# A change to a kernel

A Trainium2 kernel in raw Bass. Each change is traced through the code before it is run; then its result is given, and at the end why.

## The inputs

From the reference program:

~~~python
kernel_name = 'mk_gnn_resnorm_d2_gnn_r8_e627a1'
~~~

The reference program's inputs, by name, type and shape:

~~~text
x: float32 [6250, 64]
src: int32 [206250]
dst: int32 [206250]
edge_attr_64: float32 [206250, 64]
edge_type_4: int32 [206250]
L0_gnn_W1_w: float32 [64, 64]
L0_gnn_W1_b: float32 [64]
L0_gnn_W2_w: float32 [64, 64]
L0_gnn_W2_b: float32 [64]
L0_gnn_W_att_w: float32 [64, 64]
L0_gnn_W_att_b: float32 [64]
L0_gnn_a: float32 [128, 1]
L1_gnn_W_fc: float32 [64, 64]
L1_gnn_W_fcr: float32 [64, 64]
L1_gnn_loop_W: float32 [64, 64]
~~~

## The kernel

This version passes the check below. Parts that the changes do not touch are left out, as marked.

~~~python
import concourse.bass as bass
from concourse import mybir
from contextlib import ExitStack
P = 128
D = 64
N = 6250
E = 206250
TPC = 4
CH = TPC * P
NCH = -(-E // (2 * CH))
HT = NCH * TPC
HALF = HT * P
T = 2 * HT
SPC = 2 * TPC
NT = -(-N // P)
NPAD = NT * P
ACCW = NPAD + P
GT = 7
SHIFT = GT * P
NG = NT // GT
PAIRS = -(-GT // 2)
XW = D + 2
BIG = float(2.0 ** 100)
NW = 32
META = 12
STEP = 12
UNROLL = 8
HEAD = 2 * UNROLL
NZ = 8
BLK = -(-T // P)
AIDED = [k for k in range(2 * NZ - 1, NCH - 2, NZ)]
HW = P // 2
WIDE = 2 * UNROLL
SECOND = [k for k in range(WIDE, NCH - 2, WIDE)]
RPS = P // WIDE
def lagged(m, u, lag):
    d = u - lag
    return m * UNROLL + d, d % 4, m * (UNROLL // 4) + d // 4, d % 2, m * (UNROLL // 2) + d // 2
def ring(m, u, lag):
    d = u - lag
    return d % NZ, m * (UNROLL // NZ) + d // NZ
def pair(m, u, lag):
    d = u - lag
    return d // 2 % 4, m * (UNROLL // 8) + d // 8, d % 2 * CH
def live(m, k):
    return not isinstance(m, int) or 0 <= k < NCH
def late(m, count):
    return not isinstance(m, int) or count > 0
def run_steps(eng, lags, step, ahead=0, body=UNROLL):
    total = NCH + lags
    loops = (NCH - HEAD - ahead) // body
    per = body // UNROLL
    for s in range(HEAD):
        step(s // UNROLL, s % UNROLL)
    with eng.Fori(HEAD // UNROLL, HEAD // UNROLL + loops * per, per) as m:
        for b in range(per):
            for u in range(UNROLL):
                if per == 1:
                    step(m, u)
                else:
                    step(m + b, u, b)
    for s in range(HEAD + loops * body, total):
        step(s // UNROLL, s % UNROLL)
def edge_loads(m, k):
    if not isinstance(m, int):
        return 2
    left = min(max(E - HALF - k // 2 * 2 * CH, 0), 2 * CH)
    return 1 + (left >= P) + (left % P > 0)
def whole_slots(m, k):
    return [s for s in range(SPC) if s % 2 == 0 or not isinstance(m, int) or HALF + k * CH + s // 2 * P < E]
assert HEAD + (NCH - HEAD) // UNROLL * UNROLL <= (E - HALF) // CH
def aided(k):
    return k in AIDED
class Chain:
    def __init__(self, eng, sem, base=0):
        self.eng, self.sem, self.base, self.n = eng, sem, base, 0
    def __call__(self, ins):
        ins.then_inc(self.sem, 1)
        self.n += 1
        self.eng.wait_ge(self.sem, self.base + self.n)
def gnn_kernel(nc, x, src, dst, edge_attr, edge_type, W1, b1, W2, b2, Watt, batt, a, Wfc, Wfcr, loopW, out):
    f32, i32, u32, bf16 = mybir.dt.float32, mybir.dt.int32, mybir.dt.uint32, mybir.dt.bfloat16
    ALU, ACT, AX = mybir.AluOpType, mybir.ActivationFunctionType, mybir.AxisListType
    ds = bass.ds
    xtab = nc.dram_tensor("xtab", (NPAD, XW), f32).ap()
    htab = nc.dram_tensor("htab", (NPAD, D), f32).ap()
    negd = nc.dram_tensor("negd", (2 * HALF,), bf16).ap()
    sdd = nc.dram_tensor("sdd", (NPAD,), f32).ap()
    ctx = ExitStack()
    with ctx:
        def sb(name, shape, dt=f32):
            return ctx.enter_context(nc.sbuf_tensor(name, shape, dt))
        def sem(name):
            return ctx.enter_context(nc.semaphore(name))
# ... lines 95 to 110 left out
        iota = sb("iota", [P, P])
        iota_i = sb("iota_i", [P, P], i32)
        ones = sb("ones", [1, P])
        tiny = sb("tiny", [P, 1])
# ... lines 115 to 121 left out
        loopS = sb("loopS", [D, D])
        wl = sb("wl", [D, 8 * D + 1 + 2])
        wW1 = wl[:, 0:D]
        wW2, wWfc, wWfcr = (wl[:, i * D:(i + 2) * D] for i in (1, 3, 5))
        wAtt = wl[:, 7 * D:8 * D + 1]
        wa = wl[:, 8 * D + 1:8 * D + 3]
        bndM = sb("bndM", [P, 2])
        cont = sb("cont", [P, 1], bf16)
        join = sb("join", [P, 8])
        landed = sb("landed", [P, XW])
        src_row = sb("src_row", [1, P], i32)
        landed_act = sb("landed_act", [P, XW])
        src_act = sb("src_act", [1, HW], i32)
        zring = sb("zring", [P, NZ * SPC * XW])
        NF = 10560 - 4 * SPC * XW
        arena = sb("arena", [P, NF])
        at = [0]
        def carve(n, dt=f32):
            w = n if dt in (f32, i32, u32) else -(-n // 2)
            ap = arena[:, at[0]:at[0] + w]
            at[0] += w
            assert at[0] <= NF
            return ap if dt == f32 else ap.bitcast(dt)
        relb = sb("relb", [P, SPC])
        z = [zring[:, i * SPC * XW:(i + 1) * SPC * XW] for i in range(NZ)]
        z0 = [t.rearrange("p (s c) -> p s c", c=XW) for t in z]
        z1 = [t[:, 0:SPC * D].rearrange("p (s c) -> p s c", c=D) for t in z]
        neg = [sb(f"neg{i}", [P, 2 * CH + 1], bf16) for i in range(4)]
        M = [carve(CH) for _ in range(2)]
# ... lines 151 to 175 left out
        def carve1(n):
            ap = big[:, at1[0]:at1[0] + n]
            at1[0] += n
            assert at1[0] <= ACCW
            return ap
# ... lines 181 to 185 left out
        Y = carve1(CH)
        V = [carve1(SPC * P).rearrange("p (s c) -> p s c", c=P) for _ in range(2)]
# ... lines 188 to 198 left out
        XG = 25
# ... lines 200 to 205 left out
        ps = ctx.enter_context(nc.psum_tensor("ps", [P, 8 * 512], f32))
        def bank(i, a=0, b=512):
            return ps[:, i * 512 + a:i * 512 + b]
# ... lines 209 to 241 left out
        layers = []
        both_layers = (
            *(f"neg_loaded_{i}" for i in range(4)), *(f"z_loaded_{i}" for i in range(NZ)),
            "fwd_done", "max_done", "drop_ready", "bnd_done", "fac_product", "fac_ready",
            "onehot_ready", "sum_done", "acc_done", "aligned", "n_product", "sum_ready", "rows_done",
            "dve_epi", "centred", "squared", "var_ready", "std_ready", "join_product", "join_part", "join_done", "join_ready", "join_exp", "rows_low", "rows_high", "act_rows")
        own = (("xn_ready", "prodT", "prodTs", "w2_product", "x1_ready", "x1_kept", "x1T", "x1Ts", "h_product", "hl_product",
                "h_ready", "hl_ready", "h_stored", "layer_done"),
               ("den_out", "share_ready", "mean_ready", "root_ready", "last_rows"))
        for L in range(2):
            layers.append({n: sem(f"{n}{L}") for n in both_layers + own[L]})
            layers[L]["aided_so_far"] = L * len(AIDED)
            layers[L]["second_so_far"] = L * len(SECOND)
        s_rows_kept = sem("rows_kept")
        s_row_list = sem("row_list")
        s_act_kept = sem("act_rows_kept")
        s_act_list = sem("act_row_list")
        s_sdst_edge = sem("sdst_of_edges")
        s_score = sem("scores_ready")
        s_score_spread = sem("scores_spread")
        s_score_turned = sem("scores_turned")
        s_max_turned = sem("maxima_turned")
        s_exponent = sem("exponents_ready")
        s_exp = sem("exp_ready")
        s_score_part = sem("score_parts_done")
        s_edge_loaded = [sem(f"edge_loaded_{i}") for i in range(4)]
        s_edge_turned = sem("edges_turned")
        s_edge_out = sem("edges_turned_out")
        s_eh_turned = sem("eh_turned")
        s_eh_by_edge = sem("eh_by_edge")
        s_below_max = sem("below_maximum")
        s_exp_turned = sem("exp_turned")
        s_exp_by_edge = sem("exp_by_edge")
        s_exp_out = sem("exp_by_edge_out")
        s_sum_h_eh = sem("h_plus_eh")
        s_values = sem("values_ready")
        s_out = sem("out_stored")
        s_root = sem("root_plus_bias")
        NCONST = 22
        s_apart = sem("apart")
        def apart(eng):
            eng.sem_inc(s_apart, 1)
        block = ctx.enter_context(nc.Block())
        def v3(t):
            return t.rearrange("p (t c) -> p t c", c=D)
        def spread(t):
            return t.unsqueeze(2).to_broadcast([P, GT, D])
        def chunk_meta(eng, k, count):
            _, got = nc.values_load_multi_w_load_instructions(
                meta[0:1, ds(k * META, count)], engines=[eng.engine], min_val=0, max_val=N,
                skip_runtime_bounds_check_because="dst values, N for padding, or a difference of two")
            return got
        def step_meta(eng, m, u, lo, hi):
            _, got = nc.values_load_multi_w_load_instructions(
                by_step[0:1, ds((m * UNROLL + u) * STEP + lo, hi - lo)], engines=[eng.engine], min_val=0, max_val=N,
                skip_runtime_bounds_check_because="dst values, N for padding, or a difference of two")
            return got
        def table(t, k):
            return t[:, ds(k * SPC, SPC)]
        @block.sync
        def _(sp):
            def tiles_of(rows_, arr, done):
                whole = E // P // P * P
                nb, rest = whole // P, E // P - whole
                sp.dma_start(rows_[:, 0:nb, :], arr[0:whole * P].rearrange("(b q j) -> q b j", q=P, j=P)).then_inc(done, 16)
                sp.dma_start(rows_[0:rest, nb, :],
                             arr[whole * P:(whole + rest) * P].rearrange("(q j) -> q j", j=P)).then_inc(done, 16)
                sp.dma_start(rows_[rest:rest + 1, nb, 0:E % P],
                             arr[(whole + rest) * P:E].rearrange("(q j) -> q j", q=1)).then_inc(done, 16)
# ... lines 311 to 314 left out
            for lo, hi in ((0, full // 16 * 16), (full // 16 * 16, full)):
                sp.dma_start(xp[lo:hi, :, :], x[lo * NT:hi * NT, :].rearrange("(p t) c -> p t c", t=NT)).then_inc(s_xp, 16)
            sp.dma_start(xp[full:full + 1, 0:N - full * NT, :],
                         x[full * NT:N, :].rearrange("(p t) c -> p t c", p=1)).then_inc(s_xp, 16)
# ... lines 319 to 321 left out
            for i, lo in enumerate(range(0, NT, XG)):
                hi = min(lo + XG, NT)
                sp.wait_ge(s_xpart, 1 + i)
                sp.wait_ge(s_xtb, 1 + i)
                sp.dma_start(xtab.rearrange("(p t) c -> p t c", p=P)[:, lo:hi, :], xtb[:, lo:hi, :]).then_inc(s_xtd, 16)
            sp.wait_ge(s_const, 4)
            EP = T
            full = E // EP
            for lo, hi in ((0, full // 16 * 16), (full // 16 * 16, full)):
                sp.dma_start(drow[lo:hi, 1:EP + 1],
                             dst[lo * EP:hi * EP].rearrange("(p e) -> p e", e=EP)).then_inc(s_drow, 16)
            sp.dma_start(drow[full:full + 1, 1:E - full * EP + 1],
                         dst[full * EP:E].rearrange("(p e) -> p e", p=1)).then_inc(s_drow, 16)
            last = dst[0:(P - 1) * EP].rearrange("(p e) -> p e", e=EP)[:, EP - 1:EP]
            with nc.allow_non_contiguous_dma(reason="one element per partition"):
                sp.dma_start(drow[1:113, 0:1], last[0:112, :]).then_inc(s_drow, 16)
                sp.dma_start(drow[113:P, 0:1], last[112:P - 1, :]).then_inc(s_drow, 16)
# ... lines 339 to 341 left out
            sp.dma_start(sdd.rearrange("(p t) -> p t", p=P), sd_nodes[:, :]).then_inc(s_sdd, 16)
            sp.wait_ge(s_sdd, 16)
            sp.wait_ge(s_xpart, 2)
            sp.dma_start(sdst[:, 0:NPAD], sdd.rearrange("(o n) -> o n", o=1).to_broadcast([P, NPAD])).then_inc(s_sdl, 16)
            sp.wait_ge(s_negs, 1)
            sp.dma_start(negd.rearrange("(p e) -> p e", p=P), negs).then_inc(s_negd, 16)
            sp.wait_ge(s_negd, 16)
            sp.dma_start(cont[:, :], negd[HALF:HALF + 1].rearrange("(a b) -> a b", b=1).to_broadcast([P, 1])).then_inc(s_cont, 16)
            def list_rows(L, i):
                first = HALF + AIDED[0] * CH + 3 * P
                sp.dma_start(src_row[:, :],
                             src[ds(i * (NZ * CH) + first, P)].rearrange("(a e) -> a e", a=1)).then_inc(s_row_list, 16)
            def fetch_rows(L, tab, w, i):
                sp.wait_ge(s_row_list, (L["aided_so_far"] + i) * 16 + 16)
                for half, done in enumerate(("rows_low", "rows_high")):
                    if not isinstance(i, int):
                        sp.wait_ge(s_rows_kept, 2 * (L["aided_so_far"] + i) + half - 1)
                    apart(sp)
                    for lo in range(half * HW, (half + 1) * HW, 8):
                        _, at_ = nc.values_load_multi_w_load_instructions(
                            src_row[0:1, lo:lo + 8], engines=[sp.engine], min_val=0, max_val=N - 1,
                            skip_runtime_bounds_check_because="src holds node numbers")
                        for p in range(8):
                            sp.dma_start(landed[lo + p:lo + p + 1, 0:w], tab[ds(at_[p], 1), :]).then_inc(L[done], 16)
            def help_gather(L, tab, w):
                list_rows(L, 0)
                fetch_rows(L, tab, w, 0)
                with sp.Fori(1, len(AIDED)) as i:
                    list_rows(L, i)
                    fetch_rows(L, tab, w, i)
            sp.wait_ge(s_xtd, 32)
            help_gather(layers[0], xtab, XW)
            with sp.Fori(0, NG) as g:
                sp.wait_ge(layers[0]["h_ready"], g + 1)
                sp.dma_start(htab[ds(g * (GT * P), GT * P), :].rearrange("(t p) c -> p t c", p=P),
                             hs[:, ds(g * GT, GT), :]).then_inc(layers[0]["h_stored"], 16)
            sp.wait_ge(layers[0]["h_stored"], 16 * NG)
            help_gather(layers[1], htab, D)
            for g in range(NG):
                if g < NG - 1:
                    sp.wait_ge(layers[1]["rows_done"], g + 1)
                else:
                    sp.wait_ge(layers[1]["last_rows"], 1)
                full = min(GT, (N - g * GT * P) // P)
                sp.dma_start(out[g * GT * P:(g * GT + full) * P, :].rearrange("(t p) c -> p t c", p=P),
                             hs[:, g * GT:g * GT + full, :]).then_inc(s_out, 16)
# ... lines 388 to 391 left out
        def _(g):
# ... lines 393 to 401 left out
            g.iota(iota_i[:, :], pattern=[[1, P]], base=0, channel_multiplier=0).then_inc(s_const, 1)
            for t, value in ((ones[:, :], 1.0), (zring.rearrange("p (s c) -> p s c", c=XW)[:, :, D:D + 1], 1.0), (zero[:, :], 0.0), (tiny[:, :], 1e-30), (WRd[:, :], 0.0), (bndM[:, :], -BIG), (neg[0][:, 2 * CH:2 * CH + 1], 0.0),
                             (neg[1][:, 2 * CH:2 * CH + 1], 0.0), (neg[2][:, 2 * CH:2 * CH + 1], 0.0), (neg[3][:, 2 * CH:2 * CH + 1], 0.0), (W1b[:, :], 0.0), (xs[:, NT - 1, :], 0.0),
                             (W2d[:, :], 0.0), (WHd[:, :], 0.0), (WLd[:, :], 0.0)):
                g.memset(t, value).then_inc(s_const, 1)
            g.memset(xtb[:, :, D:D + 1], 1.0).then_inc(s_xones, 1)
            g.memset(by_step[:, :], 0).then_inc(s_const, 1)
            def gather(L, first, last, tab, zz, w, freed):
                for k in range(first, last):
                    if k >= NZ:
                        g.wait_ge(freed, k - NZ + 1)
                    for s in whole_slots(k // UNROLL, k)[:SPC - aided(k)]:
                        if k in SECOND and s == SPC - 2:
                            continue
                        rows_ = min(E - (HALF + k * CH + s // 2 * P), P) if s % 2 else P
                        g.indirect_dma_start(zz[k % NZ][0:rows_, s, 0:w], None, tab[:, :],
                                             bass.IndirectOffsetOnAxis(ap=srcT[0:rows_, k * SPC + s:k * SPC + s + 1], axis=0)
                                             ).then_inc(L[f"z_loaded_{k % NZ}"], 32 if k in SECOND and s == 0 else 16)
            g.wait_ge(s_srcT, 1)
            gather(layers[0], 0, NZ, x, z0, D, layers[0]["sum_done"])
            g.wait_ge(s_xtd, 32)
            gather(layers[0], NZ, NCH, xtab, z0, XW, layers[0]["sum_done"])
            L = layers[0]
            g.wait_ge(s_root, 1)
            for t in range(NG):
                if t >= 2:
                    g.wait_ge(L["centred"], t - 1)
                g.wait_ge(L["xn_ready"], t + 1)
                g.tensor_tensor(v3(summed[t % 2]), hs[:, t * GT:(t + 1) * GT, :], v3(share[t % 2]), ALU.add).then_inc(L["sum_ready"], 1)
            g.wait_ge(L["h_stored"], 16 * NG)
            gather(layers[1], 0, NCH, htab, z1, D, s_sum_h_eh)
            L = layers[1]
            for t in range(NG + 2):
# ... lines 435 to 448 left out
        def _(act):
# ... lines 450 to 459 left out
            for lo in range(0, NT, XG):
                hi = min(lo + XG, NT)
                act.activation(xtb[:, lo:hi, 0:D], xp[:, lo:hi, :], ACT.Copy).then_inc(s_xpart, 1)
            full = (NT - 1) * P
            act.dma_start(xs[:, 0:NT - 1, :], x[0:full, :].rearrange("(t p) c -> p t c", p=P)).then_inc(s_x, 16)
            act.dma_start(xs[0:N - full, NT - 1, :], x[full:N, :]).then_inc(s_x, 16)
            act.wait_ge(s_xtb, 2)
            act.activation(acc[:, :], zero[:, :].to_broadcast([P, ACCW + 2 * SHIFT]), ACT.Copy).then_inc(s_clear, 1)
            def exp_fac(L, m, u, lag):
                k, s4, n4, _, _ = lagged(m, u, lag)
                if live(m, k):
                    act.wait_ge(L["fac_product"], k + 1)
                    if late(m, n4):
                        act.wait_ge(L["acc_done"], (k - 3) * SPC)
                    act.activation(fac[:, 2 * s4:2 * s4 + 2], bank(7, 0, 2), ACT.Exp,
                                   scale=-1.0).then_inc(L["fac_ready"], 1)
            def load_flags(L, m, u, lag):
                k, _, _, _, _ = lagged(m, u, lag)
                p4, n8, off = pair(m, u, lag)
                if live(m, k) and not off:
                    if late(m, n8):
                        act.wait_ge(L["max_done"], k - 6)
                    for h in range(2):
                        part = negd[ds(h * HALF + k * CH, 2 * CH)].rearrange("(a e) -> a e", a=1)
                        act.dma_start(neg[p4][h * D:(h + 1) * D, 0:2 * CH], part.to_broadcast([D, 2 * CH])).then_inc(L[f"neg_loaded_{p4}"], 16)
            def load_edges(m, u, lag):
                load_flags(layers[1], m, u, lag)
                k, _, n4, _, _ = lagged(m, u, lag)
                if not live(m, k) or (u - lag) % 2:
                    return
                p2 = (u - lag) // 2 % 2
                if late(m, n4):
                    act.wait_ge(s_edge_turned, k - 2)
                by_half = ed_pair[p2].rearrange("p (i h c) -> p i h c", i=2 * TPC, h=2)
                for h in range(2):
                    left = E - HALF - k * CH if h and isinstance(m, int) else 2 * CH
                    whole, rest = min(max(left, 0), 2 * CH) // P, min(max(left, 0), 2 * CH) % P
                    if whole:
                        act.dma_start(by_half[:, 0:whole, h, :], edge_attr[ds(h * HALF + k * CH, whole * P), :].rearrange(
                            "(i p) c -> p i c", p=P)).then_inc(s_edge_loaded[p2], 16)
                    if rest:
                        act.dma_start(by_half[0:rest, whole, h, :], edge_attr[E - rest:E, :]).then_inc(s_edge_loaded[p2], 16)
            def keep_rows(L, m, u, zz, w, freed):
                for lag, half, done in ((-2, 0, "rows_low"), (1, 1, "rows_high")):
                    k, _, _, _, _ = lagged(m, u, lag)
                    if (u - lag) % NZ == NZ - 1 and (not isinstance(m, int) or aided(k)):
                        i = m - 1 if half == 0 else m - 2
                        act.wait_ge(L[done], (i + 1) * (16 * HW))
                        act.wait_ge(freed, k - NZ + 1)
                        act.activation(zz[NZ - 1][half * HW:(half + 1) * HW, SPC - 1, 0:w], landed[half * HW:(half + 1) * HW, 0:w],
                                       ACT.Copy).then_inc(s_rows_kept, 1)
            def list_act(k, half):
                act.dma_start(src_act[:, :], src[ds(k * CH + 3 * P + half * HW, HW)].rearrange("(a e) -> a e", a=1)).then_inc(s_act_list, 16)
            def keep_act(L, m, u, b, zz, w, freed):
                k = m * UNROLL + u
                if u == 0 and (b == 0 if not isinstance(m, int) else k in SECOND):
                    act.wait_ge(L["act_rows"], m * (8 * P))
                    act.wait_ge(freed, k - NZ + 1)
                    act.activation(zz[0][:, SPC - 2, 0:w], landed_act[:, 0:w], ACT.Copy).then_inc(s_act_kept, 2)
            def fetch_act(L, m, u, b, tab, w):
                b = m % 2 if isinstance(m, int) else b
                k = (m - b + 2) * UNROLL
                if isinstance(m, int) and k not in SECOND:
                    return
                if u == 0:
                    act.wait_ge(s_act_list, (2 * L["second_so_far"] + m) * 16 + 16)
                    if b == 0 and late(m, m):
                        act.wait_ge(s_act_kept, 2 * L["second_so_far"] + m)
                apart(act)
                _, at_ = nc.values_load_multi_w_load_instructions(
                    src_act[0:1, u * RPS:(u + 1) * RPS], engines=[act.engine], min_val=0, max_val=N - 1,
                    skip_runtime_bounds_check_because="src holds node numbers")
                for p in range(RPS):
                    row = b * HW + u * RPS + p
                    act.dma_start(landed_act[row:row + 1, 0:w], tab[ds(at_[p], 1), :]).then_inc(L["act_rows"], 16)
                if u == UNROLL - 1:
                    if b == 0:
                        list_act(k, 1)
                    elif not isinstance(m, int) or k + WIDE in SECOND:
                        list_act(k + WIDE, 0)
            def step0(m, u, b=0):
                L = layers[0]
                keep_rows(L, m, u, z0, XW, L["sum_done"])
                exp_fac(L, m, u, 4)
                k, _, _, s2, n2 = lagged(m, u, 4)
                if live(m, k):
                    act.wait_ge(s_exponent, k + 1)
                    if late(m, n2):
                        act.wait_ge(L["onehot_ready"], (k - 1) * SPC)
                    act.activation(pe_[:, s2 * SPC:(s2 + 1) * SPC], pd[:, s2 * SPC:(s2 + 1) * SPC], ACT.Exp).then_inc(s_exp, 1)
                k, s4, _, _, _ = lagged(m, u, 2)
                if live(m, k):
                    act.wait_ge(s_score, k + 1)
                    if late(m, k):
                        act.wait_ge(s_score_turned, k)
                    act.activation(eb.rearrange("p (s c) -> p s c", c=D),
                                   es[:, s4 * SPC:(s4 + 1) * SPC].unsqueeze(2).to_broadcast([P, SPC, D]),
                                   ACT.Copy).then_inc(s_score_spread, 1)
                load_flags(L, m, u, 0)
                keep_act(L, m, u, b, z0, XW, L["sum_done"])
                fetch_act(L, m, u, b, xtab, XW)
            act.wait_ge(s_tab, 1)
            act.wait_ge(s_xtd, 32)
            list_act(SECOND[0], 0)
            run_steps(act, 6, step0, ahead=WIDE, body=WIDE)
            def join_exp(L):
                act.wait_ge(L["join_ready"], 1)
                act.activation(join[:, 6:8], join[:, 4:6], ACT.Exp).then_inc(L["join_exp"], 1)
            def group_starts(L):
                apart(act)
                _, at_ = nc.values_load_multi_w_load_instructions(
                    group_at[0:1, 0:NG], engines=[act.engine], min_val=0, max_val=NPAD,
                    skip_runtime_bounds_check_because="first columns of node groups")
                act.wait_ge(L["join_done"], 1)
                return at_
            def align(L, at_, t, rows_):
                if t < NG:
                    if t >= 2:
                        act.wait_ge(L["n_product"], t - 1)
                    act.activation(merged[t % 2][0:rows_, :], acc[0:rows_, ds(at_[t], SHIFT)], ACT.Copy).then_inc(L["aligned"], 1)
            def square_and_root(L, t):
                act.wait_ge(L["centred"], t + 1)
                if t >= 2:
                    act.wait_ge(L["var_ready"], t - 1)
                act.activation(square[t % 2], ybuf[t % 2], ACT.Square).then_inc(L["squared"], 1)
                act.wait_ge(L["var_ready"], t + 1)
                act.activation(small[t % 2][:, 4 * GT:5 * GT], small[t % 2][:, 3 * GT:4 * GT], ACT.Sqrt).then_inc(L["std_ready"], 1)
            L = layers[0]
# ... lines 588 to 591 left out
            for t in range(NG + 2):
                q, r = t - 1, t - 2
                if t < NG:
                    act.wait_ge(L["prodT"], t + 1)
                    if t:
                        act.wait_ge(L["w2_product"], t)
                    act.activation(prodT[:, :], bank(2, 0, PAIRS * P), ACT.Copy).then_inc(L["prodTs"], 1)
                align(L, at_, t + 2, D + 1)
                if 0 <= q < NG:
                    square_and_root(L, q)
                if r >= 0:
                    act.wait_ge(L["h_product"], r + 1)
                    act.activation(hs[:, r * GT:(r + 1) * GT, :], v3(bank(6 + r % 2, 0, GT * D)), ACT.Copy).then_inc(L["h_ready"], 1)
                if 0 <= q < NG:
                    act.wait_ge(L["x1T"], q + 1)
                    act.activation(x1T[:, q * PAIRS * P:(q + 1) * PAIRS * P], bank(3, 0, PAIRS * P), ACT.Copy).then_inc(L["x1Ts"], 1)
                    act.activation(xs[:, q * GT:(q + 1) * GT, :], v3(x1b[q % 2])[:, 0:GT, :], ACT.Copy).then_inc(L["x1_kept"], 1)
            for q in range(NG):
                act.wait_ge(L["hl_product"], q + 1)
                act.activation(hl[:, q * GT:(q + 1) * GT, :], v3(bank(6 + (NG + q) % 2, 0, GT * D)), ACT.Copy).then_inc(L["hl_ready"], 1)
            act.wait_ge(L["aligned"], NG)
            act.activation(acc[:, :], zero[:, :].to_broadcast([P, ACCW + 2 * SHIFT]), ACT.Copy).then_inc(L["rows_done"], 1)
            def step1(m, u, b=0):
                L = layers[1]
# ... lines 616 to 618 left out
                if live(m, k):
                    act.wait_ge(s_exp_by_edge, k + 1)
                    if late(m, n2):
                        act.wait_ge(L["sum_done"], k - 1)
                    act.activation(V[s2][:, :, D:P], bank(4).rearrange("p (s c) -> p s c", c=D), ACT.Copy).then_inc(s_exp_out, 1)
                keep_act(L, m, u, b, z1, D, s_sum_h_eh)
                fetch_act(L, m, u, b, htab, D)
                k, _, _, s2, n2 = lagged(m, u, 0)
                if live(m, k):
                    act.wait_ge(s_edge_turned, k + 1)
                    if late(m, n2):
                        act.wait_ge(s_eh_by_edge, k - 1)
                    act.activation(edT[s2], bank(0), ACT.Copy).then_inc(s_edge_out, 1)
                k, _, _, s2, n2 = lagged(m, u, 2)
                if live(m, k):
                    act.wait_ge(s_below_max, k + 1)
                    if late(m, n2):
                        act.wait_ge(s_exp_by_edge, k - 1)
                    act.activation(Ex[s2], Xs, ACT.Exp).then_inc(s_exp_turned, 1)
                load_edges(m, u, -2)
            act.wait_ge(s_sdst_edge, NCH * SPC)
            act.wait_ge(layers[0]["h_stored"], 16 * NG)
            list_act(SECOND[0], 0)
            load_edges(0, 0, 0)
            load_edges(0, 1, 0)
            run_steps(act, 5, step1, ahead=WIDE, body=WIDE)
            L = layers[1]
            join_exp(L)
            at_ = group_starts(L)
            align(L, at_, 0, P)
            align(L, at_, 1, P)
            for t in range(NG + 2):
                if t < NG:
                    act.wait_ge(L["n_product"], t + 1)
                    if t >= 2:
                        act.wait_ge(L["share_ready"], t - 1)
                    nb = ps[:, t % 2 * 1024:t % 2 * 1024 + GT * P].rearrange("p (t c) -> p t c", c=P)
                    act.activation(v3(share[t % 2]), nb[:, :, D:P], ACT.Identity, bias=tiny[:, :]).then_inc(L["den_out"], 1)
                    align(L, at_, t + 2, P)
                if t >= 2:
                    square_and_root(L, t - 2)
        @block.tensor
        def _(pe):
            pe.wait_ge(s_const, NCONST)
            def rows_transposed(n):
                pe.wait_ge(s_rowf, n)
                for b in range(BLK):
                    q = min(P, T - b * P)
                    last = pe.transpose(ps[:, b * P:b * P + q], rowf[0:q, b, :], ident[0:q, 0:q])
                last.then_inc(s_rowT, 1)
# ... lines 669 to 687 left out
            def fac_products(L, m, u, lag):
                k, _, _, s2, n2 = lagged(m, u, lag)
                if live(m, k):
                    pe.wait_ge(L["drop_ready"], k + 1)
                    if late(m, k):
                        pe.wait_ge(L["fac_ready"], k)
                    for h in range(2):
                        last = pe.matmul(bank(7, h, h + 1), pick[:, h, :], drop[:, s2:s2 + 1], start=True, stop=True)
                    last.then_inc(L["fac_product"], 1)
            def join_products(L):
                pe.wait_ge(L["bnd_done"], NCH)
                pe.wait_ge(L["fac_ready"], NCH)
                pe.matmul(bank(7, 100, 101), pick[:, 0, :], M[(NCH - 1) % 2][:, CH - 1:CH], start=True, stop=True)
                pe.matmul(bank(7, 101, 102), pick[:, 1, :], bndM[:, (NCH - 1) % 2:(NCH - 1) % 2 + 1], start=True, stop=True).then_inc(L["join_product"], 1)
            def sums(L, m, u, lag, lhs, slots, rows_):
                k, _, _, s2, _ = lagged(m, u, lag)
                if isinstance(k, int) and k == NCH - 1:
                    join_products(L)
                if live(m, k):
# ... lines 707 to 712 left out
                    with pe.If(reach < NW):
                        for s in range(SPC):
                            last = pe.matmul(bank(5 + s % 2, 0, NW)[0:rows_, :], lhs[b][:, s, 0:rows_],
                                             oh[s2][:, s, 0:NW], start=s < 2, stop=s >= SPC - 2)
                        last.then_inc(L["sum_done"], 1)
                    with pe.Else():
                        for s in range(SPC):
                            last = pe.matmul(bank(5 + s % 2, s // 2 * P, (s // 2 + 1) * P)[0:rows_, :], lhs[b][:, s, 0:rows_],
                                             oh[s2][:, s, :], start=True, stop=True)
                        last.then_inc(L["sum_done"], 1)
            def step0(m, u):
                L = layers[0]
                sums(L, m, u, 5, z0, NZ, D + 1)
                k, _, _, s2, _ = lagged(m, u, 2)
                if live(m, k):
                    pe.wait_ge(s_score_spread, k + 1)
                    if late(m, k - 1):
                        pe.wait_ge(L["max_done"], k - 1)
                    for i in range(TPC):
                        last = pe.matmul(bank(s2, i * P, (i + 1) * P), eb[:, i * P:(i + 1) * P], ident[:, :], start=True, stop=True)
                    last.then_inc(s_score_turned, 1)
                k, _, _, s2, _ = lagged(m, u, 3)
                if live(m, k):
                    pe.wait_ge(L["max_done"], k + 1)
                    if late(m, k):
                        pe.wait_ge(s_exponent, k)
                    for i in range(TPC):
                        last = pe.matmul(bank(2, 2 * i, 2 * i + 2), M[s2][:, i * P:(i + 1) * P],
                                         ident[:, 0:P:D], start=True, stop=True)
                    last.then_inc(s_max_turned, 1)
                fac_products(L, m, u, 3)
            pe.wait_ge(s_tab, 1)
            run_steps(pe, 6, step0)
            L = layers[0]
            def n_products(t):
                pe.wait_ge(L["aligned"], t + 1)
                if t >= 2:
                    pe.wait_ge(L["xn_ready"], t - 1)
                for i in range(GT):
                    last = pe.matmul(bank(t % 2, i * (D + 1), (i + 1) * (D + 1)), merged[t % 2][0:D + 1, i * P:(i + 1) * P], W1b[:, :],
                                     start=True, stop=True)
                last.then_inc(L["n_product"], 1)
            def x1_products(q, use, weights, done):
                for i in range(PAIRS):
                    last = pe.matmul(bank(6 + use % 2, i * P, (i + 1) * P), x1T[:, (q * PAIRS + i) * P:(q * PAIRS + i + 1) * P],
                                     weights[:, :], start=True, stop=True)
                last.then_inc(L[done], 1)
# ... lines 760 to 797 left out
            def step1(m, u):
                L = layers[1]
# ... lines 800 to 814 left out
                if live(m, k):
                    pe.wait_ge(s_edge_loaded[s4 // 2], n4 * 32 + 16 * edge_loads(m, k))
                    if late(m, k):
                        pe.wait_ge(s_edge_out, k)
# ... lines 819 to 837 left out
            L = layers[1]
# ... lines 839 to 846 left out
        def _(dve):
# ... lines 848 to 854 left out
            def halves(t):
                return [t.rearrange("p (t h) -> p h t", h=2)[:, h, :] for h in range(2)]
# ... lines 857 to 921 left out
            dve.wait_ge(s_const, NCONST + 1)
            for lag, lo, width in ((1, 0, 3), (4, 3, 1), (6, 4, 3), (3, 7, 1), (5, 8, 3)):
                dve.tensor_copy(steps[:, lag:lag + NCH, lo:lo + width], metas[:, :, 0:width])
            plain, moved = (reach2[:, h, 0:NG] for h in range(2))
            chain(dve.tensor_scalar(plain, iota[0:1, 0:NG], float(SHIFT), None, ALU.mult))
# ... lines 927 to 930 left out
                last = dve.tensor_scalar(halves(biasT)[h], ps[:, h * HT:(h + 1) * HT], 0.0, 0.625, ALU.is_equal, ALU.mult)
            chain(last)
            dve.wait_ge(s_sdl, 16)
            dve.wait_ge(s_clear, 1)
            dve.wait_ge(s_negd, 16)
            dve.sem_inc(s_tab, 1)
            dve.wait_ge(s_cont, 16)
            dve.wait_ge(s_x, 32)
            dve.wait_ge(s_xtd, 32)
            dve.tensor_tensor(hs, xs[:, :, :], bank(3, 4 * D, 5 * D).unsqueeze(1).to_broadcast([P, NT, D]), ALU.add).then_inc(s_root, 1)
            def rows_landed(L, m, k, z8, n8):
                if z8 == 0 and late(m, n8 - 1):
                    dve.wait_ge(s_act_kept, 2 * L["second_so_far"] + n8 - 1)
                if z8 < NZ - 1:
                    dve.wait_ge(L[f"z_loaded_{z8}"], n8 * (16 * SPC) + 16 * len(whole_slots(m, k)))
                else:
                    dve.wait_ge(L[f"z_loaded_{z8}"], n8 * (16 * (SPC - 1)) + 16 * SPC)
                    if late(m, n8):
                        dve.wait_ge(s_rows_kept, 2 * (L["aided_so_far"] + n8))
            def scans(L, m, u, lag, scores, forward):
                k, s4, n4, s2, n2 = lagged(m, u, lag)
                p4, n8, off = pair(m, u, lag)
                dve.wait_ge(L[f"neg_loaded_{p4}"], (n8 + 1) * 32)
                prev = -BIG if isinstance(k, int) and k == 0 else M[1 - s2][:, CH - 1:CH]
                if late(m, k - 1):
                    dve.wait_ge(L["bnd_done"], k)
# ... lines 957 to 961 left out
                if late(m, n2):
                    dve.wait_ge(L["fac_product"], k - 1)
                if isinstance(k, int) and k == 0:
                    dve.memset(drop[:, 0:1], 0.0).then_inc(L["drop_ready"], 1)
                else:
                    dve.tensor_scalar(drop[:, s2:s2 + 1], M[s2][:, 0:1], prev, 0.0, ALU.subtract, ALU.max).then_inc(L["drop_ready"], 1)
                dve.scalar_tensor_tensor(bndM[:, s2:s2 + 1], M[s2][:, 0:1], bnd[:, ds(k, 1)], bndM[:, 1 - s2:2 - s2],
                                         ALU.add, ALU.max).then_inc(L["bnd_done"], 1)
            def join_factors(L):
# ... lines 971 to 981 left out
                dve.sem_inc(L["join_ready"], 1)
            def add_windows(L, m, u, lag, rows_, reach, first):
                k, s4, _, _, _ = lagged(m, u, lag)
                if not live(m, k):
                    return
                if isinstance(k, int) and k == NCH - 1:
                    join_factors(L)
                dve.wait_ge(L["sum_done"], k + 1)
                dve.wait_ge(L["fac_ready"], k + 1)
                apart(dve)
# ... lines 992 to 1014 left out
            def step0(m, u):
                L = layers[0]
# ... lines 1017 to 1020 left out
                if live(m, k):
# ... lines 1022 to 1026 left out
                    with dve.If(near < NW):
# ... lines 1028 to 1031 left out
                        for h in range(2):
                            dve.tensor_tensor(both[:, h, :, :], ohn[s4].rearrange("p (i h) w -> p h i w", h=2)[:, h, :, :],
                                              sdst[:, ds(first[h], NW)].unsqueeze(1).to_broadcast([P, TPC, NW]), ALU.mult).then_inc(s_sdst_edge, 1)
                        dve.wait_ge(s_sdst_edge, k * SPC + 3)
                        dve.tensor_reduce(mine, junk.rearrange("p (s w) -> p s w", w=NW), AX.X, ALU.add).then_inc(s_sdst_edge, SPC - 3)
# ... lines 1037 to 1048 left out
                if live(m, k):
# ... lines 1050 to 1056 left out
                    else:
                        dve.tensor_tensor(ts[:, sl], us[:, sl], z0[z8][:, :, D + 1], ALU.add).then_inc(s_score_part, 1)
                    dve.wait_ge(s_score_part, 2 * k + 1)
                    dve.tensor_tensor(ubb[:, sl], ts[:, sl], table(biasT, k), ALU.add).then_inc(s_score_part, 1)
# ... lines 1061 to 1078 left out
                if live(m, k):
                    dve.wait_ge(s_exp, k + 1)
                    if late(m, n2):
                        dve.wait_ge(L["sum_done"], k - 1)
                    apart(dve)
                    with dve.If(mid < NW):
# ... lines 1085 to 1091 left out
            def join_halves(L, rows_, chain):
                dve.wait_ge(L["join_exp"], 1)
                apart(dve)
                at_ = chunk_meta(dve, 0, 3)[2:]
                dve.wait_ge(L["acc_done"], NCH * SPC)
                for h in range(2):
                    one = acc[0:rows_, ds(at_[0] + h * SHIFT, 1)]
                    chain(dve.tensor_scalar(one, one, join[0:rows_, 6 + h:7 + h], None, ALU.mult))
                seam = acc[0:rows_, ds(at_[0], SHIFT)]
                dve.tensor_tensor(seam, seam, acc[0:rows_, ds(at_[0] + SHIFT, SHIFT)], ALU.add).then_inc(L["join_done"], 1)
            def mean(L, chain, t):
                sm = small[t % 2][:, GT:2 * GT]
                chain(dve.tensor_reduce(sm, v3(ybuf[t % 2]), AX.X, ALU.add))
                return dve.tensor_scalar(sm, sm, 1.0 / D, None, ALU.mult)
            def centre(L, chain, t):
                chain(mean(L, chain, t))
                y = v3(ybuf[t % 2])
                if L is layers[1]:
                    dve.wait_ge(L["centred"], t)
                dve.tensor_tensor(y, y, spread(small[t % 2][:, GT:2 * GT]), ALU.subtract).then_inc(L["centred"], 1)
            def variance(L, chain, t):
                sm = small[t % 2]
                dve.wait_ge(L["squared"], t + 1)
                chain(dve.tensor_reduce(sm[:, 2 * GT:3 * GT], v3(square[t % 2]), AX.X, ALU.add))
                dve.tensor_scalar(sm[:, 3 * GT:4 * GT], sm[:, 2 * GT:3 * GT], 1.0 / D, 1e-5, ALU.mult, ALU.add).then_inc(L["var_ready"], 1)
            def reciprocal_root(L, t):
                root = small[t % 2][:, 4 * GT:5 * GT]
                dve.wait_ge(L["std_ready"], t + 1)
                return dve.reciprocal(root, root)
            def scale(L, chain, t, dest):
                chain(reciprocal_root(L, t))
                return dve.tensor_tensor(dest, v3(ybuf[t % 2]), spread(small[t % 2][:, 4 * GT:5 * GT]), ALU.mult)
            L = layers[0]
# ... lines 1125 to 1166 left out
            def step1(m, u):
                L = layers[1]
# ... lines 1169 to 1180 left out
                if live(m, k):
                    if late(m, n2):
                        dve.wait_ge(L["sum_done"], k - 1)
                    apart(dve)
                    with dve.If(mid < NW):
# ... lines 1186 to 1202 left out
            L = layers[1]
# ... lines 1204 to 1230 left out
_INS = ['x', 'src', 'dst', 'edge_attr_64', 'edge_type_4', 'L0_gnn_W1_w', 'L0_gnn_W1_b', 'L0_gnn_W2_w', 'L0_gnn_W2_b',
        'L0_gnn_W_att_w', 'L0_gnn_W_att_b', 'L0_gnn_a', 'L1_gnn_W_fc', 'L1_gnn_W_fcr', 'L1_gnn_loop_W']
_OUTS = [((N, D), 'float32')]
def kernel(**inputs):
# ... lines 1235 to 1240 left out
    for name in _INS:
        a = _np.ascontiguousarray(inputs[name])
        arrays[f"in_{name}_dram"] = a
        args.append(nc.dram_tensor(f"in_{name}_dram", a.shape, _mybir.dt.from_np(a.dtype), kind="ExternalInput").ap())
    for i, (shape, dtype) in enumerate(_OUTS):
        dt = _mybir.dt.from_np(_np.dtype(dtype))
        args.append(nc.dram_tensor(f"out_{i}_dram", shape, dt, kind="ExternalOutput").ap())
# ... lines 1248 to 1252 left out
~~~

## The check

Each version is built for the chip and then run in the instruction-level simulator with its race detector on. The run must end, and the outputs must be finite and agree with the reference within bounds. A version can fail by a data race, a semaphore race, a deadlock, NaN or inf, wrong values, a read of memory that it has not written, or a refusal by the build. The simulator fills memory that was never written with NaN and refuses most reads of bytes that still belong to an earlier tile.

## Change 1, to the kernel above

~~~diff
--- before.py
+++ after.py
@@ -33,6 +33,10 @@
 WIDE = 2 * UNROLL
 SECOND = [k for k in range(WIDE, NCH - 2, WIDE)]
 RPS = P // WIDE
+EVERY = [k for k in range(WIDE, NCH - 2, UNROLL)]
+RPS0 = 13
+MORE = P - UNROLL * RPS0
+LISTS0 = len(EVERY) + 1
 def lagged(m, u, lag):
     d = u - lag
     return m * UNROLL + d, d % 4, m * (UNROLL // 4) + d // 4, d % 2, m * (UNROLL // 2) + d // 2
@@ -131,7 +135,8 @@
         landed = sb("landed", [P, XW])
         src_row = sb("src_row", [1, P], i32)
         landed_act = sb("landed_act", [P, XW])
-        src_act = sb("src_act", [1, HW], i32)
+        src_act = sb("src_act", [1, UNROLL * RPS0], i32)
+        src_more = sb("src_more", [1, MORE], i32)
         zring = sb("zring", [P, NZ * SPC * XW])
         NF = 10560 - 4 * SPC * XW
         arena = sb("arena", [P, NF])
@@ -251,11 +256,13 @@
         for L in range(2):
             layers.append({n: sem(f"{n}{L}") for n in both_layers + own[L]})
             layers[L]["aided_so_far"] = L * len(AIDED)
-            layers[L]["second_so_far"] = L * len(SECOND)
+            layers[L]["kept_so_far"] = L * len(EVERY)
+            layers[L]["second"] = SECOND if L else EVERY
         s_rows_kept = sem("rows_kept")
         s_row_list = sem("row_list")
         s_act_kept = sem("act_rows_kept")
         s_act_list = sem("act_row_list")
+        s_more_rows = sem("more_rows")
         s_sdst_edge = sem("sdst_of_edges")
         s_score = sem("scores_ready")
         s_score_spread = sem("scores_spread")
@@ -264,7 +271,7 @@
         s_exponent = sem("exponents_ready")
         s_exp = sem("exp_ready")
         s_score_part = sem("score_parts_done")
-        s_edge_loaded = [sem(f"edge_loaded_{i}") for i in range(4)]
+        s_edge_loaded = [sem(f"edge_loaded_{i}") for i in range(2)]
         s_edge_turned = sem("edges_turned")
         s_edge_out = sem("edges_turned_out")
         s_eh_turned = sem("eh_turned")
@@ -351,10 +358,29 @@
                 first = HALF + AIDED[0] * CH + 3 * P
                 sp.dma_start(src_row[:, :],
                              src[ds(i * (NZ * CH) + first, P)].rearrange("(a e) -> a e", a=1)).then_inc(s_row_list, 16)
+            def fetch_more(i):
+                if not isinstance(i, int):
+                    sp.wait_ge(s_act_kept, i)
+                    apart(sp)
+                for lo in range(0, MORE, 8):
+                    _, at_ = nc.values_load_multi_w_load_instructions(
+                        src_more[0:1, lo:lo + 8], engines=[sp.engine], min_val=0, max_val=N - 1,
+                        skip_runtime_bounds_check_because="src holds node numbers")
+                    for p in range(8):
+                        row = UNROLL * RPS0 + lo + p
+                        sp.dma_start(landed_act[row:row + 1, 0:XW], xtab[ds(at_[p], 1), :]).then_inc(s_more_rows, 16)
+            def list_more(i):
+                first = EVERY[0] * CH + 3 * P + UNROLL * RPS0
+                sp.dma_start(src_more[:, :],
+                             src[ds(i * (UNROLL * CH) + first, MORE)].rearrange("(a e) -> a e", a=1)).then_inc(s_row_list, 16)
             def fetch_rows(L, tab, w, i):
-                sp.wait_ge(s_row_list, (L["aided_so_far"] + i) * 16 + 16)
+                lists = L["aided_so_far"] + len(EVERY) + i + 1
+                if L is layers[0] and not (isinstance(i, int) and i == len(EVERY)):
+                    lists = i * 2 + 2
+                sp.wait_ge(s_row_list, lists * 16)
+                apart(sp)
                 for half, done in enumerate(("rows_low", "rows_high")):
-                    if not isinstance(i, int):
+                    if not isinstance(i, int) or i:
                         sp.wait_ge(s_rows_kept, 2 * (L["aided_so_far"] + i) + half - 1)
                     apart(sp)
                     for lo in range(half * HW, (half + 1) * HW, 8):
@@ -369,8 +395,17 @@
                 with sp.Fori(1, len(AIDED)) as i:
                     list_rows(L, i)
                     fetch_rows(L, tab, w, i)
+            def help_both(i):
+                list_rows(layers[0], i)
+                list_more(i)
+                fetch_rows(layers[0], xtab, XW, i)
+                fetch_more(i)
             sp.wait_ge(s_xtd, 32)
-            help_gather(layers[0], xtab, XW)
+            help_both(0)
+            with sp.Fori(1, len(EVERY)) as i:
+                help_both(i)
+            list_rows(layers[0], len(EVERY))
+            fetch_rows(layers[0], xtab, XW, len(EVERY))
             with sp.Fori(0, NG) as g:
                 sp.wait_ge(layers[0]["h_ready"], g + 1)
                 sp.dma_start(htab[ds(g * (GT * P), GT * P), :].rearrange("(t p) c -> p t c", p=P),
@@ -411,12 +446,12 @@
                     if k >= NZ:
                         g.wait_ge(freed, k - NZ + 1)
                     for s in whole_slots(k // UNROLL, k)[:SPC - aided(k)]:
-                        if k in SECOND and s == SPC - 2:
+                        if k in L["second"] and s == SPC - 2:
                             continue
                         rows_ = min(E - (HALF + k * CH + s // 2 * P), P) if s % 2 else P
                         g.indirect_dma_start(zz[k % NZ][0:rows_, s, 0:w], None, tab[:, :],
                                              bass.IndirectOffsetOnAxis(ap=srcT[0:rows_, k * SPC + s:k * SPC + s + 1], axis=0)
-                                             ).then_inc(L[f"z_loaded_{k % NZ}"], 32 if k in SECOND and s == 0 else 16)
+                                             ).then_inc(L[f"z_loaded_{k % NZ}"], 32 if k in L["second"] and s == 0 else 16)
             g.wait_ge(s_srcT, 1)
             gather(layers[0], 0, NZ, x, z0, D, layers[0]["sum_done"])
             g.wait_ge(s_xtd, 32)
@@ -509,7 +544,34 @@
                         act.activation(zz[NZ - 1][half * HW:(half + 1) * HW, SPC - 1, 0:w], landed[half * HW:(half + 1) * HW, 0:w],
                                        ACT.Copy).then_inc(s_rows_kept, 1)
             def list_act(k, half):
-                act.dma_start(src_act[:, :], src[ds(k * CH + 3 * P + half * HW, HW)].rearrange("(a e) -> a e", a=1)).then_inc(s_act_list, 16)
+                act.dma_start(src_act[:, 0:HW], src[ds(k * CH + 3 * P + half * HW, HW)].rearrange("(a e) -> a e", a=1)).then_inc(s_act_list, 16)
+            def list_act0(k):
+                act.dma_start(src_act[:, :], src[ds(k * CH + 3 * P, UNROLL * RPS0)].rearrange("(a e) -> a e", a=1)).then_inc(s_act_list, 16)
+            def keep_act0(m, u):
+                L = layers[0]
+                k = m * UNROLL + u
+                if u == 0 and (not isinstance(m, int) or k in EVERY):
+                    act.wait_ge(L["act_rows"], (m - 1) * (UNROLL * RPS0 * 16))
+                    act.wait_ge(s_more_rows, (m - 1) * (MORE * 16))
+                    act.wait_ge(L["sum_done"], k - NZ + 1)
+                    act.activation(z0[0][:, SPC - 2, :], landed_act[:, :], ACT.Copy).then_inc(s_act_kept, 1)
+            def fetch_act0(m, u):
+                k = (m + 1) * UNROLL
+                if isinstance(m, int) and k not in EVERY:
+                    return
+                if u == 0:
+                    act.wait_ge(s_act_list, m * 16)
+                    if late(m, m - 1):
+                        act.wait_ge(s_act_kept, m - 1)
+                apart(act)
+                _, at_ = nc.values_load_multi_w_load_instructions(
+                    src_act[0:1, u * RPS0:(u + 1) * RPS0], engines=[act.engine], min_val=0, max_val=N - 1,
+                    skip_runtime_bounds_check_because="src holds node numbers")
+                for p in range(RPS0):
+                    row = u * RPS0 + p
+                    act.dma_start(landed_act[row:row + 1, :], xtab[ds(at_[p], 1), :]).then_inc(layers[0]["act_rows"], 16)
+                if u == UNROLL - 1 and (not isinstance(m, int) or k + UNROLL in EVERY):
+                    list_act0(k + UNROLL)
             def keep_act(L, m, u, b, zz, w, freed):
                 k = m * UNROLL + u
                 if u == 0 and (b == 0 if not isinstance(m, int) else k in SECOND):
@@ -522,9 +584,9 @@
                 if isinstance(m, int) and k not in SECOND:
                     return
                 if u == 0:
-                    act.wait_ge(s_act_list, (2 * L["second_so_far"] + m) * 16 + 16)
+                    act.wait_ge(s_act_list, (LISTS0 + m) * 16 + 16)
                     if b == 0 and late(m, m):
-                        act.wait_ge(s_act_kept, 2 * L["second_so_far"] + m)
+                        act.wait_ge(s_act_kept, L["kept_so_far"] + m)
                 apart(act)
                 _, at_ = nc.values_load_multi_w_load_instructions(
                     src_act[0:1, u * RPS:(u + 1) * RPS], engines=[act.engine], min_val=0, max_val=N - 1,
@@ -537,7 +599,7 @@
                         list_act(k, 1)
                     elif not isinstance(m, int) or k + WIDE in SECOND:
                         list_act(k + WIDE, 0)
-            def step0(m, u, b=0):
+            def step0(m, u):
                 L = layers[0]
                 keep_rows(L, m, u, z0, XW, L["sum_done"])
                 exp_fac(L, m, u, 4)
@@ -556,12 +618,12 @@
                                    es[:, s4 * SPC:(s4 + 1) * SPC].unsqueeze(2).to_broadcast([P, SPC, D]),
                                    ACT.Copy).then_inc(s_score_spread, 1)
                 load_flags(L, m, u, 0)
-                keep_act(L, m, u, b, z0, XW, L["sum_done"])
-                fetch_act(L, m, u, b, xtab, XW)
+                keep_act0(m, u)
+                fetch_act0(m, u)
             act.wait_ge(s_tab, 1)
             act.wait_ge(s_xtd, 32)
-            list_act(SECOND[0], 0)
-            run_steps(act, 6, step0, ahead=WIDE, body=WIDE)
+            list_act0(EVERY[0])
+            run_steps(act, 6, step0, ahead=UNROLL)
             def join_exp(L):
                 act.wait_ge(L["join_ready"], 1)
                 act.activation(join[:, 6:8], join[:, 4:6], ACT.Exp).then_inc(L["join_exp"], 1)
@@ -638,6 +700,7 @@
                 load_edges(m, u, -2)
             act.wait_ge(s_sdst_edge, NCH * SPC)
             act.wait_ge(layers[0]["h_stored"], 16 * NG)
+            act.wait_ge(s_act_list, LISTS0 * 16)
             list_act(SECOND[0], 0)
             load_edges(0, 0, 0)
             load_edges(0, 1, 0)
@@ -940,7 +1003,10 @@
             dve.tensor_tensor(hs, xs[:, :, :], bank(3, 4 * D, 5 * D).unsqueeze(1).to_broadcast([P, NT, D]), ALU.add).then_inc(s_root, 1)
             def rows_landed(L, m, k, z8, n8):
                 if z8 == 0 and late(m, n8 - 1):
-                    dve.wait_ge(s_act_kept, 2 * L["second_so_far"] + n8 - 1)
+                    copies = n8 - 1
+                    if isinstance(m, int) and L is layers[0]:
+                        copies = min(copies, len(EVERY))
+                    dve.wait_ge(s_act_kept, L["kept_so_far"] + copies)
                 if z8 < NZ - 1:
                     dve.wait_ge(L[f"z_loaded_{z8}"], n8 * (16 * SPC) + 16 * len(whole_slots(m, k)))
                 else:
~~~

### Trace

Step 1. Hunks in order.
- Constants EVERY, RPS0=13, MORE=24 and LISTS0 are added.
- SBUF: `src_act` grows from 64 to 104 int32 and `src_more` [1,24] is new.
- Per-layer keys `kept_so_far` and `second` replace `second_so_far`. Semaphore `more_rows` is added, and `s_edge_loaded` shrinks from 4 to 2.
- Sync: `fetch_more` and `list_more` are added. `fetch_rows` gets new `s_row_list` targets and an extra wait case. Layer 0 uses `help_both`, then one trailing list and fetch.
- Pool: `gather` skips slot 6 for `L["second"]`.
- Scalar: `list_act` is sliced. `list_act0`, `keep_act0` and `fetch_act0` serve layer 0, `fetch_act` waits change, and layer 0 runs with ahead=8 and body 8. One wait is added before the layer 1 `list_act`.
- Vector: `rows_landed` has a new `s_act_kept` target.

Step 2. Numbers. CH=512, NCH=202, HALF=103424. AIDED is 15,23,...,199, 24 items. SECOND is 16,...,192 by 16, 12 items. EVERY is 16,...,192 by 8, 23 items. LISTS0=24. UNROLL*RPS0=104 and MORE=24, together 128 rows.

Step 3. Are the right edges fetched? Slot 6 is even with s//2=3, so its edges start at k*512+384. `list_act0` reads 104 from there. `list_more(i)` reads 24 from `i*4096 + 8192 + 384 + 104`, which is EVERY[i]*512+384+104. Destination rows 0..103 come from scalar and `UNROLL * RPS0 + lo + p` gives 104..127. No row is missed or written twice.

Step 4. Scalar loop, layer 0. loops=(202-16-8)//8=22, so m runs 2..23, then steps 192..207 follow with m=24,25 as ints. `fetch_act0` fires at m=1 (k=16), at m=2..23 (k=24..192), and not at m=24 (k=200): 23 rounds. `keep_act0` fires at m=2..23 and m=24 (k=192): 23 copies. At m=2 it waits for act_rows 1664 = 104*16 and more_rows 384 = 24*16. At m=24 it waits for 38272 and 8832, exactly the totals. The body of loop trip m=12 waits 18304 = 11*1664, the eleven rounds for k=16..96. These match.

Step 5. Could 38272 exceed what a semaphore holds? The earlier maximum on `act_rows` was 12*128*16=24576. The Trainium skill does not say what the largest value is. No printed line bounds it, so this stays a residual risk, not a finding.

Step 6. List counts on scalar. One list comes before the loop, one at m=1 u=7 (k+8=24 in EVERY), and one in each of 22 trips, the last with k+8=200: 24 = LISTS0. The last reads src from 102784 to 102888, inside E. `act.wait_ge(s_act_list, m * 16)` at m=1 needs 16 (first list), at m=2 needs 32, at m=23 needs 368 (23rd list). The unused 24th list might still be writing `src_act` when layer 1 writes it, but `act.wait_ge(s_act_list, LISTS0 * 16)` orders that. In layer 1, m=0 waits 25*16 after the 25th list and m=1 waits 26*16 after `list_act(k, 1)`. Exact.

Step 7. Is `landed_act` overwritten before it is copied? In scalar m=2, `keep_act0` is issued before `fetch_act0`, which waits for `s_act_kept` m-1=1, the count that copy raises. Sync's `fetch_more(1)` waits for `s_act_kept` 1 as well. `fetch_more(0)` has no previous reader. For i=22 it waits 22, the copy of EVERY[21]. Both writers are held back.

Step 8. `s_row_list`. Two lists are in flight, `src_row` and `src_more`. The skill's page on DMA warns that a shared semaphore can pass a partial threshold early. Here round i waits (2i+2)*16, every increment issued so far, so nothing partial can satisfy it. The trailing i=23 gives 0+23+23+1=47; issued 46+1=47. Layer 1 gives 24+23+0+1=48 for its first. Its last, i=23, waits 71 = 47+24. Exact. `src_more` is loaded only after that wait, and `list_more(i+1)` is issued after the loads of `fetch_more(i)` on the same sequencer.

Step 9. `rows_kept`. With `if not isinstance(i, int) or i`, i=23 waits 45 and 46. Copies for i=22 raise it to 46. Scalar does low i at step (i+1, u=5) and high i at (i+2, u=0), so values 2i+1 and 2i+2 arise in that order. Layer 1 keeps base 48, with i=0 unwaited as before.

Step 10. Does sync's new serial order deadlock? Sync does rows 0 and more 0 with no copy wait. Scalar at (1,5) needs rows_low of 0, at (2,0) needs rows_high of 0 and more 0: available. Sync rows 1 needs kept 1 then 2, given at (1,5) and (2,0). More 1 needs the copy at (2,0), and scalar needs more 1 only at (3,0). Middle: more 10 needs copy 10 at (11,0), needed at (12,0). Last: more 22 needs copy 22 at (23,0), needed at (24,0). Rows 23 is required at (24,5) and follows more 22. No cycle.

Step 11. Ring slot 0. `keep_act0` waits for `sum_done` k-7; k=16 needs 9, so k=8 has been summed. Pool skips slot 6 for those k and slot 0 gives 32: 32+6*16=128, the per-round count in `rows_landed`. The copy carries all 66 columns of `xtab`, the ones column included.

Step 12. `rows_landed`. Layer 0, k=16: n8=2, target 1. k=192: target 23. k=200: 24, clamped to 23 when m is an int. Could a symbolic m meet k=200? Vector's `run_steps` with ahead 0 has m up to 24. A lag from 0 to 7 gives n8=m=24 at d=0, target 23. The lag passed lies in left-out step0 lines, so it is not guessed. Layer 1: k=16 waits 24 and the first copy raises 23 to 25. k=24 waits 25, already held. k=192 waits 46 and copy 12 brings 47. k=200 waits 47. `fetch_act` at m=2 waits 25, after one copy; at m=4 it waits 27. Exact.

Step 13. Edge semaphores: `p2 = (u - lag) // 2 % 2` and `s_edge_loaded[s4 // 2]` index only 0 and 1. Thirteen register loads in one call replace eight; the Trainium skill does not say what limit the builder has. SBUF growth is 160+96 bytes, and the full total cannot be formed from the printed lines.

Step 14. Layer switch. Layer 1's first `landed_act` write follows scalar's wait on `h_stored` 16*NG. That comes after layer 0's sums of k=192, which need its copy through `rows_landed`. Partitions 104..127, written by sync in layer 0, were all awaited in `s_more_rows` 8832. This is ordered.

Step 15. Weighing. No fault is found. The riskiest new access is sync's write of `landed_act` rows 104..127 while scalar copies the tile; `sp.wait_ge(s_act_kept, i)` closes it. Remaining doubt is the 38272 count, the 13-value load, the SBUF total and the unseen lag. The forecast is that the version passes.

Verdict before the run: it passes the check (chance of passing: 83 in 100).

### Result

The version passed the check.

## Why change 1 passed

A near version failed with a semaphore race:

~~~text
SemaphoreRace: Activation (I-17198) waits for semaphore $230 act_row_list >= 384, which can be met by Activation (I-16876) (incremented it to 384) and also by Activation (I-17192) (incremented it to 400): on hardware the wait may pass after either.
~~~

From that version to this one:

~~~diff
--- before.py
+++ after.py
@@ -37,4 +37,5 @@
 RPS0 = 13
 MORE = P - UNROLL * RPS0
+LISTS0 = len(EVERY) + 1
 def lagged(m, u, lag):
     d = u - lag
@@ -359,8 +360,7 @@
                              src[ds(i * (NZ * CH) + first, P)].rearrange("(a e) -> a e", a=1)).then_inc(s_row_list, 16)
             def fetch_more(i):
-                sp.wait_ge(s_row_list, i * 32 + 32)
                 if not isinstance(i, int):
                     sp.wait_ge(s_act_kept, i)
-                apart(sp)
+                    apart(sp)
                 for lo in range(0, MORE, 8):
                     _, at_ = nc.values_load_multi_w_load_instructions(
@@ -379,4 +379,5 @@
                     lists = i * 2 + 2
                 sp.wait_ge(s_row_list, lists * 16)
+                apart(sp)
                 for half, done in enumerate(("rows_low", "rows_high")):
                     if not isinstance(i, int) or i:
@@ -584,5 +585,5 @@
                     return
                 if u == 0:
-                    act.wait_ge(s_act_list, (L["kept_so_far"] + m) * 16 + 16)
+                    act.wait_ge(s_act_list, (LISTS0 + m) * 16 + 16)
                     if b == 0 and late(m, m):
                         act.wait_ge(s_act_kept, L["kept_so_far"] + m)
@@ -700,4 +701,5 @@
             act.wait_ge(s_sdst_edge, NCH * SPC)
             act.wait_ge(layers[0]["h_stored"], 16 * NG)
+            act.wait_ge(s_act_list, LISTS0 * 16)
             list_act(SECOND[0], 0)
             load_edges(0, 0, 0)
~~~

The easiest place to break is the handover of `s_act_list` between layers. Layer 0 issues 24 lists: one before the loop, one at m=1 and one in each of 22 trips. They reach 384. The last, for k=200, is never read, so no layer 0 wait on `s_act_list` covers it. Two lines cover it now. `act.wait_ge(s_act_list, LISTS0 * 16)` waits for 384 before `list_act(SECOND[0], 0)` is issued, and `(LISTS0 + m) * 16 + 16` then asks for 400 at m=0.

The near version used `(L["kept_so_far"] + m) * 16 + 16`. With 23 copies kept, that is 384, one list short, and the wait before the layer 1 list was missing. Its message matches: `act_row_list >= 384` could be met by I-16876 (to 384), likely the unused 24th list, and by I-17192 (to 400), likely layer 1's first. The deciding rule: an increment that a wait does not count, but that could help to meet it in place of a counted one, must be ordered after the wait or after the increments that it counts. Here the one to 400 was ordered after neither.

The Trainium skill's page on DMA adds that two DMAs in flight on one semaphore can fill a count early. With its target one list short, the near version could on a chip load row numbers from `src_act` before its list landed (not run).

The near version's other differences, the removed `i * 32 + 32` wait on `s_row_list` and the moved `apart(sp)`, which raises `s_apart`, concern semaphores that the message does not name.

The trace in hindsight. The forecast was right. Step 6 decided it: it counted 24 lists, noticed that the last one has no reader, and closed both the overlap on `src_act` and the layer 1 targets 400 and 416 with the right lines. Recounted: 23 rounds, 38272 and 8832 increments, row lists 47, 48 and 71, and kept copies 23, 25 and 47 all hold. Step 12 rested on a left-out lag. The result settles, for builder and simulator only, the doubts of steps 5 and 13: the count 38272, the load of 13 values and the space in SBUF. It does not settle a chip's semaphore limit.

To carry over. When one semaphore counts prefetches over two phases, count the DMAs issued, the unread last one included, rather than the items consumed. Base the next phase's targets on that count, and wait for the leftover DMA before the next one is issued.
